# A change to a kernel

A Trainium2 kernel in Tile. Each change is traced through the code before it is run; then its result is given, and at the end why.

## The inputs

From the reference program:

~~~python
kernel_name = 'mk_adaln_attn_ffn_d1_seqx_r4_ac83b5'
~~~

The reference program's inputs, by name, type and shape:

~~~text
x: float32 [2, 1024, 256]
cond_8: float32 [2, 8]
L0_cond_W_base: float32 [256, 256]
L0_cond_b_base: float32 [256]
L0_cond_As: float32 [8, 16, 256]
L0_cond_Bs: float32 [8, 256, 16]
L0_attn_in_proj_w: float32 [1024, 256]
L0_attn_out_proj_w: float32 [256, 512]
L0_attn_conv_w_f: float32 [512, 4]
L0_attn_conv_b_f: float32 [512]
L0_attn_x_proj_w_f: float32 [48, 512]
L0_attn_dt_proj_w_f: float32 [512, 16]
L0_attn_dt_proj_b_f: float32 [512]
L0_attn_A_log_f: float32 [512, 16]
L0_attn_D_f: float32 [512]
L0_attn_conv_w_r: float32 [512, 4]
L0_attn_conv_b_r: float32 [512]
L0_attn_x_proj_w_r: float32 [48, 512]
L0_attn_dt_proj_w_r: float32 [512, 16]
L0_attn_dt_proj_b_r: float32 [512]
L0_attn_A_log_r: float32 [512, 16]
L0_attn_D_r: float32 [512]
L0_cond2_weight: float32 [8, 256, 256]
L0_cond2_mask: float32 [256, 256]
L0_cond2_bias: float32 [256]
L0_ffn_Wg: float32 [256, 8]
L0_ffn_bg: float32 [8]
L0_ffn_W1: float32 [8, 256, 1024]
L0_ffn_W2: float32 [8, 1024, 256]
L0_ffn_W3: float32 [8, 256, 1024]
~~~

## The kernel

This version passes the check below. Parts that the changes do not touch are left out, as marked.

~~~python
from contextlib import ExitStack
from functools import partial
import concourse.bass as bass
import concourse.tile as tile
from concourse import mybir
from concourse.bass import ds, ts
from concourse.masks import make_identity, make_upper_triangular
from concourse._compat import with_exitstack
F32 = mybir.dt.float32
BF16 = mybir.dt.bfloat16
I32 = mybir.dt.int32
AF = mybir.ActivationFunctionType
ALU = mybir.AluOpType
AX = mybir.AxisListType
PSUM = bass.MemoryType.PSUM
P = 128
B, L, DM = 2, 1024, 256
NT = B * L
DI, NS, DTR, DC = 512, 16, 16, 4
NE, HF = 8, 1024
TC = 512
KD = DM // P
KI = DI // P
KH = HF // P
NCH = L // TC
PADX = DC - 1
QW = 32
NI = P // QW
NG = NS // NI
NQ = DI // QW
LORA_SCALE = 2.0
NTC = NT // TC
NTT = NT // P
NBLK = 2 * NTT + NE - 1
FIRST = 8
WBUFS = 3
ROW_B, ROW_C, ROW_DT, XROWS = 0, 32, 64, 80
# ... lines 38 to 61 left out
):
    nc = tc.nc
    const = ctx.enter_context(tc.tile_pool(name="const", bufs=1))
    ident = const.tile([P, P], F32, name="ident")
    make_identity(nc, ident)
    xT = const.tile([P, KD, NT], F32, name="xT")
    xT_src = xT_in.rearrange("(k p) t -> p k t", p=P)
    wbotT = const.tile([P, B, KD, DM], F32, name="wbotT")
    c2_bias_sb = const.tile([P, KD], F32, name="c2_bias_sb")
    moe_dram = ctx.enter_context(tc.tile_pool(name="moe_dram", bufs=1, space=bass.MemoryType.DRAM))
    yrows = moe_dram.tile([NT + P, DM], F32, name="yrows")
    xrows = moe_dram.tile([NT + P, DM], F32, name="xrows")
    xrows0 = moe_dram.tile([L, DM], F32, name="xrows0")
    in_eff = const.tile([P, B, KD, 2 * DI], F32, name="in_eff")
    xp = const.tile([P, KI, L + 2 * PADX], F32, name="xp")
    wg_sb = const.tile([P, KD, NE], F32, name="wg_sb")
    bg_sb = const.tile([P, NE], F32, name="bg_sb")
    logits = const.tile([P, NTT, NE], F32, name="logits")
    consumed = const.tile([P, NE], F32, name="consumed")
    eid = const.tile([P, WBUFS + NBLK], F32, name="eid")
    ctl = const.tile([P, 2, NBLK], I32, name="ctl")
    pair = ctx.enter_context(tc.tile_pool(name="pair", bufs=2))
    small = ctx.enter_context(tc.tile_pool(name="small", bufs=2))
    mamba = ExitStack()
    dram = mamba.enter_context(tc.tile_pool(name="dram", bufs=2, space=bass.MemoryType.DRAM))
    mconst = mamba.enter_context(tc.tile_pool(name="mconst", bufs=1))
    in_bias = mconst.tile([P, 2 * KI], F32, name="in_bias")
    dirs = []
    for tag, (conv_w, conv_b, xprojT, dtprojT, dt_b, a_log, d_skip) in (("f", dir_f), ("r", dir_r)):
        dirs.append(
            dict(
                conv_w=mconst.tile([P, KI, DC], F32, name=f"conv_w_{tag}"),
                conv_b=mconst.tile([P, KI], F32, name=f"conv_b_{tag}"),
                xprojT=mconst.tile([P, KI, XROWS], F32, name=f"xprojT_{tag}"),
                dtprojT=mconst.tile([XROWS, DI], F32, name=f"dtprojT_{tag}"),
                dt_b=mconst.tile([P, KI], F32, name=f"dt_b_{tag}"),
                a=mconst.tile([P, NQ, NG], F32, name=f"a_{tag}"),
                d=mconst.tile([P, KI], F32, name=f"d_{tag}"),
                ddiag=mconst.tile([P, KI, P], F32, name=f"ddiag_{tag}"),
            )
        )
    def load_dir(rev):
        conv_w, conv_b, xprojT, dtprojT, dt_b, a_log, d_skip = (dir_f, dir_r)[rev]
        w = dirs[rev]
        nc.scalar.dma_start(w["conv_w"], conv_w.rearrange("(k p) c -> p k c", p=P))
        nc.scalar.dma_start(w["conv_b"], conv_b)
# ... lines 108 to 114 left out
        nc.scalar.dma_start(w["d"], d_skip)
    def ready_dir(rev):
        w = dirs[rev]
        nc.scalar.activation(w["a"], w["a"], AF.Exp)
        nc.gpsimd.tensor_scalar(w["a"], w["a"], -1.0, None, ALU.mult)
        for d in range(KI):
            nc.gpsimd.tensor_scalar(w["ddiag"][:, d, :], ident, w["d"][:, d : d + 1], None, ALU.mult)
    cdiag = mconst.tile([P, KI, DC, P], F32, name="cdiag")
    def conv_diagonals(rev, d):
        for k in range(DC):
            nc.gpsimd.tensor_scalar(
                cdiag[:, d, k, :], ident, dirs[rev]["conv_w"][:, d, k : k + 1], None, ALU.mult
            )
    with (
        tc.tile_pool(name="fold_sb", bufs=1) as fsb,
        tc.tile_pool(name="c2", bufs=1) as c2,
        tc.tile_pool(name="fold_ps", bufs=2, space=PSUM) as fps,
    ):
        w_baseT_sb = fsb.tile([P, KD, DM], F32, name="w_baseT_sb")
        asT_sb = fsb.tile([P, KD, P], F32, name="asT_sb")
        bsT_sb = fsb.tile([P, DM], F32, name="bsT_sb")
        crow_sb = fsb.tile([P, B], F32, name="crow_sb")
        b_base_sb = fsb.tile([P, KD], F32, name="b_base_sb")
        in_projT_sb = fsb.tile([P, KD, 2 * DI], F32, name="in_projT_sb")
# ... lines 139 to 152 left out
        as_ps = fps.tile([P, DM], F32, tag="w", name="as_ps")
        for k in range(KD):
            nc.tensor.transpose(as_ps[:, ts(k, P)], asT_sb[:, k, :], ident)
        as_sb = fsb.tile([P, DM], F32, name="as_sb")
        nc.vector.tensor_copy(as_sb, as_ps)
        bsT_w = fsb.tile([P, B, DM], F32, name="bsT_w")
        w_eff = fsb.tile([P, B, KD, DM], F32, name="w_eff")
        def effective(b):
# ... lines 161 to 163 left out
            for m in range(KD):
                pw = fps.tile([P, DM], F32, tag="w", name=f"pw_{b}_{m}")
# ... lines 166 to 174 left out
        def effective_in(b, n):
            for k in range(KD):
                pe = fps.tile([P, DI], F32, tag="e", name=f"pe_{b}_{k}_{n}")
                for m in range(KD):
                    nc.tensor.matmul(
                        pe,
                        w_eff[:, b, m, ts(k, P)],
                        in_projT_sb[:, m, ts(n, DI)],
                        start=(m == 0),
                        stop=(m == KD - 1),
                    )
                nc.vector.tensor_copy(in_eff[:, b, k, ts(n, DI)], pe)
        def bias_in(n):
            pib = fps.tile([P, KI], F32, tag="w", name=f"pib_{n}")
            for m in range(KI):
                for k in range(KD):
                    nc.tensor.matmul(
                        pib[:, m : m + 1],
                        in_projT_sb[:, k, ds(n * DI + m * P, P)],
                        b_base_sb[:, k : k + 1],
                        start=(k == 0),
                        stop=(k == KD - 1),
                    )
            nc.vector.tensor_copy(in_bias[:, ts(n, KI)], pib)
# ... lines 199 to 207 left out
        c2_w_sb = c2.tile([P, NE, KD, DM], F32, name="c2_w_sb")
        c2_m_sb = c2.tile([P, KD, DM], F32, name="c2_m_sb")
        y_sb = c2.tile([P, B * NE], F32, name="y_sb")
# ... lines 211 to 217 left out
        for b in range(B):
            wb = wbotT[:, b]
            for g in range(NE):
                y_bg = y_sb[:, b * NE + g : b * NE + g + 1]
                if g == 0:
                    nc.vector.tensor_scalar(wb, c2_w_sb[:, g], y_bg, None, ALU.mult)
                else:
                    nc.vector.scalar_tensor_tensor(wb, c2_w_sb[:, g], y_bg, wb, ALU.mult, ALU.add)
# ... lines 226 to 228 left out
    out_projT_sb = mconst.tile([P, KI, DM], F32, name="out_projT_sb")
# ... lines 230 to 240 left out
    fold = mconst.tile([P, QW], F32, name="fold")
# ... lines 242 to 245 left out
    hpool = mamba.enter_context(tc.tile_pool(name="hpool", bufs=4, **own))
    ring = mamba.enter_context(tc.tile_pool(name="ring", bufs=3, **own))
    ps_b = mamba.enter_context(tc.tile_pool(name="ps_b", bufs=1, space=PSUM, **own))
    ps_a = mamba.enter_context(tc.tile_pool(name="ps_a", bufs=2, space=PSUM, **own))
    ps_y = mamba.enter_context(tc.tile_pool(name="ps_y", bufs=1, space=PSUM, **own))
    ps_m = mamba.enter_context(tc.tile_pool(name="ps_m", bufs=1, space=PSUM, **own))
    order = []
    for b in range(B):
        order += [(b, 0, c) for c in range(NCH)] + [(b, 1, c) for c in reversed(range(NCH))]
    nblk = len(order)
    total = nblk * NQ
    starting = True
    turn_no = [0]
    def bank(name):
        turn_no[0] += 1
        if starting and turn_no[0] % 3:
            return ps_a.tile([P, TC], F32, tag="da", name=name)
        return ps_m.tile([P, TC], F32, tag="mm", name=name)
    nc.gpsimd.memset(xp[:, :, 0:PADX], 0.0)
    nc.gpsimd.memset(xp[:, :, PADX + L : L + 2 * PADX], 0.0)
    def project(ps, b, m, cols):
        for k in range(KD):
            nc.tensor.matmul(
                ps, in_eff[:, b, k, ts(m, P)], xT[:, k, cols], start=(k == 0), stop=(k == KD - 1)
            )
    def step(product, act=(), hold=1, vector=(), pool=(), then=()):
        return dict(
            product=product,
            act=list(act),
            hold=hold,
            vector=list(vector),
            pool=list(pool),
            then=list(then),
        )
    def step_in(b, c, m):
        box = {}
        def product():
            box["ps"] = bank(f"px_{b}_{c}_{m}")
            project(box["ps"], b, m, ds(b * L + c * TC, TC))
        def evict():
            nc.scalar.activation(
                xp[:, m, ds(PADX + c * TC, TC)],
                box["ps"],
                AF.Identity,
                bias=in_bias[:, m : m + 1],
            )
        return step(product, [evict])
    szs = {}
    def step_gate(i, m):
        b, rev, c = order[i]
        box = {}
        def product():
            if m == 0:
                szs[i] = pair.tile([P, KI, TC], F32, tag="sz", name=f"sz_{i}")
            box["ps"] = bank(f"pz_{i}_{m}")
            project(box["ps"], b, KI + m, ds(b * L + c * TC, TC))
        def evict():
            nc.scalar.activation(
                szs[i][:, m, :], box["ps"], AF.Identity, bias=in_bias[:, KI + m : KI + m + 1]
            )
        return step(product, [evict])
    blocks = {}
    def steps_prepare(i):
        b, rev, c = order[i]
        w = dirs[rev]
        nm = f"{b}_{rev}_{c}"
        blk = blocks[i] = {}
        blk["xc"] = xc = pair.tile([P, KI, TC], F32, tag="xc", name=f"xc_{nm}")
        out = []
        def conv(d):
            box = {}
            def product():
                box["ps"] = bank(f"pcv_{nm}_{d}")
                for k in range(DC):
                    off = c * TC + (2 * PADX - k if rev else k)
                    nc.tensor.matmul(
                        box["ps"],
                        cdiag[:, d, k, :],
                        xp[:, d, ds(off, TC)],
                        start=(k == 0),
                        stop=(k == DC - 1),
                    )
            def evict():
                done = nc.scalar.activation(
                    xc[:, d, :],
                    box["ps"],
                    AF.Silu if starting else AF.Identity,
                    bias=w["conv_b"][:, d : d + 1],
                )
                if starting and d == KI - 1:
                    exp_and_log_after(done)
            return step(product, [evict])
        def exp_and_log_after(done):
            with tc.issue_after(done.ins):
                nc.scalar.preload_act_table_set("natural_log_exp_and_others")
        def silus():
            if rev:
                nc.scalar.activation(szs[i], szs[i], AF.Silu)
            exp_and_log_after(nc.scalar.activation(xc, xc, AF.Silu))
        def x_proj():
            box = {}
            def product():
                box["ps"] = bank(f"pd_{nm}")
                for k in range(KI):
                    nc.tensor.matmul(
                        box["ps"][0:XROWS, :],
                        w["xprojT"][:, k, :],
                        xc[:, k, :],
                        start=(k == 0),
                        stop=(k == KI - 1),
                    )
            def evict():
                blk["xdbl"] = small.tile([XROWS, TC], F32, tag="xdbl", name=f"xdbl_{nm}")
                nc.scalar.copy(blk["xdbl"], box["ps"][0:XROWS, :])
            def write_c():
                blk["crow"] = dram.tile([NI, NG * TC], F32, tag="crow", name=f"crow_{nm}")
                nc.sync.dma_start(
                    blk["crow"].rearrange("i (s t) -> (i s) t", s=NG),
                    blk["xdbl"][ROW_C : ROW_C + NS, :],
                )
            def read_c(s):
                if s == 0:
                    blk["c4"] = pair.tile([P, NG, TC], F32, tag="c4", name=f"c4_{nm}")
                nc.sync.dma_start(
                    blk["c4"][:, s, :],
                    blk["crow"][:, ts(s, TC)].unsqueeze(1).to_broadcast([NI, QW, TC]),
                )
            reads = [partial(read_c, s) for s in range(NG)]
            return step(product, [evict], then=[write_c, None, *reads])
        def delta(d):
            box = {}
            def product():
                box["ps"] = bank(f"pt_{nm}_{d}")
                nc.tensor.matmul(
                    box["ps"],
                    w["dtprojT"][ROW_DT : ROW_DT + DTR, ts(d, P)],
                    blk["xdbl"][ROW_DT : ROW_DT + DTR, :],
                    start=True,
                    stop=True,
                )
                if d == 0:
                    blk["rows"] = dram.tile([2, DI, TC], F32, tag="rows", name=f"rows_{nm}")
            def tile_(tag):
                box[tag] = small.tile([P, TC], F32, tag=tag, name=f"{tag}_{nm}_{d}")
                return box[tag]
            bias = w["dt_b"][:, d : d + 1]
            adder = nc.vector if starting and d < 2 else nc.gpsimd
            def evict1():
                nc.scalar.activation(tile_("dt"), box["ps"], AF.Relu, bias=bias)
            def evict2():
                nc.scalar.activation(tile_("ev"), box["ps"], AF.Abs, bias=bias)
            def act1():
                nc.scalar.activation(box["ev"], box["ev"], AF.Exp, scale=-1.0)
            def act2():
                nc.scalar.activation(tile_("u"), box["ev"], AF.Identity, bias=1.0)
            def act3():
                nc.scalar.activation(tile_("av"), box["u"], AF.Ln)
            def act4():
                nc.scalar.activation(box["u"], box["u"], AF.Identity, bias=-1.0)
            def add1():
                adder.tensor_tensor(box["ev"], box["ev"], box["u"], ALU.subtract)
            def add2():
                adder.tensor_tensor(box["av"], box["av"], box["ev"], ALU.add)
            def add3():
                adder.tensor_tensor(box["dt"], box["dt"], box["av"], ALU.add)
            def add4():
                adder.tensor_tensor(box["u"], box["dt"], xc[:, d, :], ALU.mult)
            def write1():
                nc.sync.dma_start(blk["rows"][0, ts(d, P), :], box["dt"])
            def write2():
                blk["wrote"] = nc.sync.dma_start(blk["rows"][1, ts(d, P), :], box["u"])
                blk["written"] = d + 1
            return step(
                product,
                [evict1, evict2, act1, act2, act3, act4],
                hold=2,
                pool=[add1, add2, add3, add4],
                then=[write1, write2],
            )
        out += [conv(d) for d in range(KI)]
        if i + 1 < nblk and order[i + 1][1] != rev:
            out[-1]["pool"] += [partial(conv_diagonals, 1 - rev, d) for d in range(KI)]
        if not starting:
            out[-1]["act"].append(silus)
            out[-1]["hold"] = 2
        out.append(x_proj())
        out += [delta(d) for d in range(KI)]
        return out
    def step_out(i, m):
        b, rev, c = order[i]
        box = {}
        def product():
            assert (i, KI - 1) in taken
            box["ps"] = bank(f"po_{i}_{m}")
            for k in range(KI):
                nc.tensor.matmul(
                    box["ps"],
                    out_projT_sb[:, k, ts(m, P)],
                    ysums[c][:, k, :],
                    start=(k == 0),
                    stop=(k == KI - 1),
                )
        def evict():
            x_m = xT[:, m, ds(b * L + c * TC, TC)]
            nc.vector.tensor_tensor(x_m, x_m, box["ps"], ALU.add)
        return step(product, hold=0, vector=[evict])
    taken = set()
    states, ysums, hbs, spreads, das, quads = {}, {}, {}, {}, {}, {}
    def broadcast_b(i):
        b4 = blocks[i]["b4"] = ps_b.tile([P, NG, TC], F32, tag="b4", name=f"b4_{i}")
        for s in range(NG):
            nc.tensor.matmul(
                b4[:, s, :],
                sel[:, s].rearrange("n i c -> n (i c)"),
                blocks[i]["xdbl"][ROW_B : ROW_B + NS, :],
                start=True,
                stop=True,
            )
    def spread(j):
        i, g = divmod(j, NQ)
        rows = blocks[i]["rows"]
        assert blocks[i].get("written", 0) > g // NI, (i, g)
        out = []
        for w, tag in enumerate(("dt4", "dtx4")):
            t = ring.tile([P, TC], F32, tag=tag, name=f"{tag}_{j}")
            nc.sync.dma_start(
                t, rows[w, ts(g, QW), :].unsqueeze(0).to_broadcast([NI, QW, TC])
            )
            out.append(t)
        spreads[j] = out
    def decay(j, s):
        if j >= total:
            return
        i, g = divmod(j, NQ)
        da = das[j, s] = ps_a.tile([P, TC], F32, tag="da", name=f"da_{j}_{s}")
        a = dirs[order[i][1]]["a"]
        nc.scalar.activation(da, spreads[j][0], AF.Exp, scale=a[:, g, s : s + 1])
    def inject(j):
        i, g = divmod(j, NQ)
        b, rev, c = order[i]
        if i % NCH == 0 and g == 0:
            states[b, rev] = small.tile([P, NQ, NG], F32, tag="state", name=f"state_{i}")
        hb = hbs[j] = hpool.tile([P, NG, TC], F32, tag="hb", name=f"hb_{j}")
        nc.vector.tensor_tensor(
            hb,
            spreads[j][1].unsqueeze(1).to_broadcast([P, NG, TC]),
            blocks[i]["b4"],
            ALU.mult,
        )
    def scan(j, s):
        i, g = divmod(j, NQ)
        b, rev, c = order[i]
        turned = -1 if rev else 1
        h_s = hbs[j][:, s, ::turned]
        nc.vector.tensor_tensor_scan(
            h_s,
            das.pop((j, s))[:, ::turned],
            h_s,
            0.0 if i % NCH == 0 else states[b, rev][:, g, s : s + 1],
            ALU.mult,
            ALU.add,
        )
    def readout(j):
        i, g = divmod(j, NQ)
        b, rev, c = order[i]
        hb = hbs[j]
        if i % NCH != NCH - 1:
            nc.gpsimd.tensor_copy(states[b, rev][:, g, :], hb[:, :, 0 if rev else TC - 1])
        if j + 1 < total:
            nc.gpsimd.tensor_tensor(hb, hb, blocks[i]["c4"], ALU.mult)
            return
        for s in range(NG):
            eng = nc.vector if s == NG - 1 else nc.gpsimd
            eng.tensor_tensor(hb[:, s, :], hb[:, s, :], blocks[i]["c4"][:, s, :], ALU.mult)
    def add_states(group):
        i, g = divmod(group[0], NQ)
        b, rev, c = order[i]
        d = g // NI
        w, xc = dirs[rev], blocks[i]["xc"]
        if g % NI == 0:
            yp = quads[i] = ps_y.tile([P, TC], F32, tag="yp", name=f"yp_{i}_{d}")
            nc.tensor.matmul(
                yp, w["ddiag"][:, d, :], xc[:, d, :], start=True, stop=False, skip_group_check=True
            )
            if rev:
                nc.tensor.matmul(
                    yp, ident, ysums[c][:, d, :], start=False, stop=False, skip_group_check=True
# ... lines 533 to 548 left out
    def take(i, d):
        b, rev, c = order[i]
        if not rev and d == 0:
            ysums[c] = pair.tile([P, KI, TC], F32, tag="ysum", name=f"ysum_{i}")
        yp, ysum = quads[i], ysums[c]
        taken.add((i, d))
        if rev:
            nc.vector.tensor_tensor(ysum[:, d, :], szs[i][:, d, :], yp, ALU.mult)
        else:
            nc.scalar.copy(ysum[:, d, :], yp)
    outs, b_left = {}, []
    def last_out(m, ks):
        if m not in outs:
            if m == 0:
                outs[m] = ps_m.tile([P, TC], F32, tag="mm", name="po_last_0")
            else:
                b_left.append(ps_b.tile([P, NG, TC], F32, tag="b4", name="b_left"))
# ... lines 566 to 574 left out
    XT = in_eff[:, 0, :, 0:TC]
    xr = in_eff[:, 0, :, TC : 2 * TC].rearrange("p h (q m) -> p h q m", m=DM)
    NQC = TC // P
    NT0 = L // P
    def rows_product(px, t, m):
        for k in range(KD):
            nc.tensor.matmul(
                px,
                wbotT[:, t * TC // L, k, ts(m, P)],
                xT[:, k, ts(t, TC)],
                start=(k == 0),
                stop=(k == KD - 1),
            )
    def rows_evict(px, m):
        nc.scalar.activation(XT[:, m, :], px, AF.Identity, bias=c2_bias_sb[:, m : m + 1])
    def rows_sum(t, m):
        acc = xT[:, m, ts(t, TC)]
        nc.gpsimd.tensor_tensor(acc, acc, XT[:, m, :], ALU.add)
    def logits_product(plog):
        for q in range(NQC):
            for k in range(KD):
                nc.tensor.matmul(
                    plog[:, q, :],
                    XT[:, k, ts(q, P)],
                    wg_sb[:, k, :],
                    start=(k == 0),
                    stop=(k == KD - 1),
                )
    def logits_evict(plog, t):
        nc.vector.tensor_tensor(
            logits[:, ts(t, NQC), :], plog, bg_sb.unsqueeze(1).to_broadcast([P, NQC, NE]), ALU.add
        )
    def turn_rows(pt, h):
        for q in range(2):
            for k in range(KD):
                nc.tensor.transpose(pt[:, q, ts(k, P)], XT[:, k, ts(2 * h + q, P)], ident)
    def turn_evict(pt, h):
        nc.scalar.copy(xr[:, h], pt)
    def write_rows(t, h, eng):
        for dest in (xrows, xrows0)[: 2 if t < NCH else 1]:
            eng.dma_start(
                dest[ds(t * TC + h * 2 * P, 2 * P), :].rearrange("(q p) m -> p q m", p=P), xr[:, h]
            )
    def steps_rows(t):
        def banked(shape, product, evict, nm):
            box = {}
            def start():
                n = 1
                for k in shape[1:]:
                    n *= k
                ps = bank(nm)[:, 0:n]
                if len(shape) == 3:
                    ps = ps.rearrange("p (a b) -> p a b", a=shape[1])
                box["ps"] = ps
                product(ps)
            return start, lambda: evict(box["ps"])
        out = []
        for m in range(KD):
# ... lines 633 to 635 left out
            sums = [partial(rows_sum, t, k) for k in range(KD)] if m == KD - 1 else []
            out.append(step(start, [evict], pool=sums))
        start, evict = banked([P, NQC, NE], logits_product, partial(logits_evict, t=t), f"plog_{t}")
        out.append(step(start, hold=0, vector=[evict]))
        for h in range(2):
            start, evict = banked(
                [P, 2, DM], partial(turn_rows, h=h), partial(turn_evict, h=h), f"pxr_{t}_{h}"
            )
            out.append(step(start, [evict], then=[partial(write_rows, t, h, nc.sync)]))
        return out
    col = const.tile([P, P], F32, name="col")
    col128 = const.tile([P, NBLK], F32, name="col128")
    rank = const.tile([P, NE], F32, name="rank")
    place = const.tile([P, 3], F32, name="place")
    tilenum = const.tile([P, NTT], F32, name="tilenum")
    ones = const.tile([P, P], BF16, name="ones")
    earlier = const.tile([P, P], BF16, name="earlier")
    def routing_constants():
        def iota(t, pattern, base=0, per_partition=0):
            nc.gpsimd.iota(
                t,
                pattern=pattern,
                base=base,
                channel_multiplier=per_partition,
                allow_small_or_imprecise_dtypes=True,
            )
# ... lines 662 to 666 left out
        iota(place[:, 1:2], [[0, 1]], base=NT + P, per_partition=1)
        nc.gpsimd.memset(place[:, 2:3], 0.0)
        make_upper_triangular(nc, earlier, val=1.0, diag=False)
        nc.gpsimd.memset(ones, 1.0)
        nc.gpsimd.tensor_tensor(earlier, earlier, ones, ALU.subtract)
        nc.gpsimd.memset(eid[:, 0:WBUFS], -1.0)
    gates_of, index_of = {}, {}
    def routing(ph, f32, bf16, hoff):
# ... lines 675 to 677 left out
        V = nc.vector
        E = nc.gpsimd if ph == 0 else V
        G = [P, nt, NE]
        def tiles(flat_, **sizes):
            names = " ".join(sizes)
            return flat_.rearrange(f"p ({names}) -> p {names}", **sizes)
# ... lines 684 to 689 left out
        seg = tiles(f32(NE * nt), e=NE, t=nt)
        nc.gpsimd.memset(seg, 1.0)
        nc.gpsimd.memset(seg[:, :, 0:1], 0.0)
        rank_b = rank.unsqueeze(1).to_broadcast(G)
        def argmax(i, logit):
            top, hot = tops[:, i], hots[:, i]
            return [
                lambda: V.tensor_reduce(top, logit, AX.X, ALU.max),
                lambda: V.tensor_tensor(
                    hot, logit, top.unsqueeze(2).to_broadcast(G), ALU.is_equal
                ),
                lambda: V.tensor_tensor(hot, hot, rank_b, ALU.mult),
                lambda: V.tensor_reduce(win, hot, AX.X, ALU.max),
                lambda: V.tensor_tensor(hot, rank_b, win.unsqueeze(2).to_broadcast(G), ALU.is_equal),
            ]
# ... lines 705 to 718 left out
        ]
        r["exp"] = [lambda: nc.scalar.activation(g2, g2, AF.Exp)]
        r["denominator"] = [lambda: E.tensor_scalar(g1, g2, 1.0, None, ALU.add)]
        r["inverse"] = [lambda: nc.vector.reciprocal(g1, g1)]
        vals = tiles(bf16(5 * n2), c=5, n=n2)
        rest = f32(n2)
        flat = gates.rearrange("p i t -> p (i t)")
        def number(i):
            return lambda: E.tensor_copy(vals[:, 0, ts(i, nt)], tilenum[:, 0:nt])
# ... lines 728 to 752 left out
        box = {}
        def rank_product(ps):
            box["rank"] = ps[:, 0 : npairs + NE]
            pr = ps[:, 0:npairs]
            nc.tensor.matmul(
                pr, ones, cum.rearrange("p e t -> p (e t)"), start=True, stop=False
            )
            nc.tensor.matmul(
                pr, earlier, picked.rearrange("p e t -> p (e t)"), start=False, stop=True
            )
            nc.tensor.matmul(
                ps[:, npairs : npairs + NE], ones, cum[:, :, nt - 1], start=True, stop=True
            )
        r["rank"] = rank_product
        r["rank_out"] = [lambda: nc.scalar.copy(ranked, box["rank"])]
        K = nt
# ... lines 769 to 771 left out
        FB = [P, NE, K]
# ... lines 773 to 793 left out
        ET = [P, NE, nt]
        r["places"] = [lambda: V.tensor_tensor(starts, ends, per, ALU.subtract)]
        if ph == 0:
            r["places"] += [
                lambda: V.tensor_scalar(lo, starts, float(nb), float(P), ALU.min, ALU.mult),
                lambda: V.tensor_scalar(hi, ends, float(nb), float(P), ALU.min, ALU.mult),
                lambda: V.tensor_tensor(consumed, hi, lo, ALU.subtract),
                lambda: V.tensor_scalar(lo, starts, float(P), None, ALU.mult),
            ]
        else:
            r["places"] += [
                lambda: V.tensor_scalar(lo, starts, float(P), None, ALU.mult),
                lambda: V.tensor_tensor(lo, lo, consumed, ALU.subtract),
            ]
# ... lines 808 to 823 left out
        OK = [P, n2, nb + 1]
# ... lines 825 to 842 left out
        after = tiles(f32(nb * NE), k=nb, e=NE)
        AB = [P, nb, NE]
        cols = ds(WBUFS + j0, nb)
        r["experts"] = [
# ... lines 847 to 852 left out
            lambda: V.tensor_reduce(eid[:, cols], after, AX.X, ALU.add),
            lambda: V.tensor_scalar(eid[:, cols], eid[:, cols], float(NE - 1), None, ALU.min),
            lambda: V.tensor_copy(ctl[:, 0, ds(j0, nb)], eid[:, cols]),
            lambda: V.tensor_tensor(
# ... lines 857 to 860 left out
        PARTS = 4
        HV = [P, n2 // PARTS, 5, nb]
        def values(part):
            return lambda: E.tensor_tensor(
                hv[:, part],
                hot[:, part].unsqueeze(2).to_broadcast(HV),
                vals[:, :, part].rearrange("p c n -> p n c").unsqueeze(3).to_broadcast(HV),
                ALU.mult,
            )
        r["values"] = [values(ts(k, n2 // PARTS)) for k in range(PARTS)]
        def places_hot(i):
            if ph == 0:
                return [
                    partial(
# ... lines 875 to 877 left out
                        off[:, i * nt + k : i * nt + k + 1],
                        None,
                        ALU.is_equal,
                    )
                    for k in range(nt)
                ]
            HO = [P, nt, P]
# ... lines 885 to 895 left out
        def slots_product(ps):
            box["slots"] = ps[:, 0 : 5 * nb]
            for n in range(n2):
                nc.tensor.matmul(
                    box["slots"],
                    hoff[n // nt][:, n % nt, :],
                    hv[:, n].rearrange("p c k -> p (c k)"),
                    start=(n == 0),
                    stop=(n == n2 - 1),
                )
        r["slots"] = slots_product
        r["slots_out"] = [lambda: nc.scalar.copy(slots, box["slots"])]
        gate = gates_of[ph] = const.tile([P, nb], F32, name=f"gate_{ph}")
        index = index_of[ph] = const.tile([P, nb], I32, name=f"index_{ph}")
# ... lines 910 to 925 left out
    def slot_of(j):
        ph = int(j >= FIRST)
        return ph, j - ph * FIRST
    def gather(j, xg):
        ph, k = slot_of(j)
        nc.gpsimd.indirect_dma_start(
            out=xg,
            out_offset=None,
            in_=xrows if ph else xrows0,
            in_offset=bass.IndirectOffsetOnAxis(ap=index_of[ph][:, k : k + 1], axis=0),
        )
# ... lines 937 to 946 left out
    def load_first(part):
        if not first_expert:
            first_expert.append(nc.sync.value_load(ctl[0:1, 0, 0:1], min_val=0, max_val=NE - 1))
        e = ds(first_expert[0], 1)
        w1_sb, w3_sb, w2_sb = wbufs[0]
# ... lines 952 to 961 left out
    def load_weights(j):
        if j < WBUFS:
            wbufs.append(
                (
                    pair.tile([P, KD, HF], F32, tag="sz", name=f"w1_{j}"),
                    pair.tile([P, KD, HF], F32, tag="xc", name=f"w3_{j}"),
                    pair.tile([P, KH, DM], F32, tag="c4", name=f"w2_{j}"),
# ... lines 969 to 978 left out
    with tc.high_priority():
        last = []
        for st in [step_in(0, 0, m) for m in range(KI)] + steps_prepare(0):
            st["product"]()
            for f in st["act"] + st["pool"]:
                f()
            if st["pool"]:
                for f in st["then"]:
                    f()
            else:
                last += [f for f in st["then"] if f]
            if blocks[0].get("written") == 2 and last:
                with tc.issue_after(blocks[0]["wrote"].ins):
                    for f in last:
# ... lines 993 to 996 left out
    def background(i):
        b, rev, c = order[i]
        new = [k for k in range(1, nblk) if order[k][0] != order[k - 1][0]]
        first = [step_in(0, 1, m) for m in range(KI)] if i == 0 else []
        out = [step_out(i - 1, m) for m in range(KD)] if i and order[i - 1][1] else []
        between = []
        if i + 1 in new:
            between += [step_in(b + 1, 1, m) for m in range(KI)]
        if i + 2 in new:
            between += [step_in(b + 1, 0, m) for m in range(KI)]
        if i + 2 < nblk and order[i + 2][1]:
            between += [step_gate(i + 2, m) for m in range(KI)]
        if i + 1 == nblk:
            return t00[2:] + out + [rank_step] + t11 + [None, slot_step]
        *conv, x_proj, d0, d1, d2, d3 = steps_prepare(i + 1)
        assert len(conv) == KI
        deltas = [d0, d1, d2, d3]
        tail = []
        if i + 3 == nblk:
            tail = t01[:2]
        elif i + 2 == nblk:
            between, tail = t01[2:] + t00[:1], t00[1:2]
        rest = [None, x_proj]
        for st in deltas:
            rest += [st, between.pop(0) if between else None]
        return first + conv[:2] + out + conv[2:] + rest + between + tail
    t01, t00, t11 = (steps_rows(t) for t in (1, 0, NCH + 1))
    extra = {}
    def beside(i, g, **what):
        at = extra.setdefault(i * NQ + g, dict(sp=[], act=[], vector=[], pool=[]))
        for k, fs in what.items():
            at[k] += fs
    beside(5, 0, pool=[routing_constants])
    r0 = {}
    def route_first():
        slots = [
            small.tile([P, TC], F32, tag=tag, name=f"route_{tag}") for tag in ("dt", "ev", "u")
        ]
        free = [0] * len(slots)
        def f32(n):
            k = next(k for k in range(len(slots)) if free[k] + n <= TC)
            free[k] += n
            return slots[k][:, free[k] - n : free[k]]
        half = small.tile([P, 2 * TC], BF16, tag="av", name="route_av")
        used = [0]
        def bf16(n):
            used[0] += n
            assert used[0] <= 2 * TC
            return half[:, used[0] - n : used[0]]
        hoff = [
            small.tile([P, NT0, P], BF16, tag=tag, name=f"hoff_0_{tag}") for tag in ("dt", "ev")
        ]
        r0.update(routing(0, f32, bf16, hoff))
        r0["xg"] = small.tile([P, 2, DM], F32, tag="u", name="xg_first")
        halves = small.tile([P, 2, DM], F32, tag="av", name="zeros")
        nc.gpsimd.memset(halves[:, 0, :], 0.0)
        r0["zeros"] = halves[:, 0, :]
        r0["xs"] = halves[:, 1, :].rearrange("p (k t) -> p k t", k=KD)
    def zero(t0, n):
        nc.sync.dma_start(
            yrows[ds(t0 * P, n * P), :].rearrange("(t p) m -> p t m", p=P),
            r0["zeros"].unsqueeze(1).to_broadcast([P, n, DM]),
        )
    def zero_spare():
        nc.sync.dma_start(xrows[NT : NT + P, :], r0["zeros"])
        zero(NTT, 1)
    def run(*keys):
        def f():
            for k in keys:
                for g in r0[k]:
                    g()
        return [f]
    def run_rank():
        return r0["rank"](bank("prank"))
    def run_slots():
        return r0["slots"](bank("pslot"))
    rank_step = step(run_rank, run("rank_out"))
    slot_step = step(run_slots, run("slots_out"))
    last_block = nblk - 1
    for k in range(4):
        beside(last_block, 1 + k, sp=[partial(zero, k * NTT // 4, NTT // 4)])
    beside(last_block, 5, sp=[zero_spare])
    beside(last_block, 0, act=[route_first])
    beside(last_block, 1, vector=run("first"))
    beside(last_block, 2, vector=run("second"))
    beside(last_block, 3, vector=run("picked", "cum"))
    beside(last_block, 4, act=run("exp"))
    beside(last_block, 5, pool=run("denominator"))
    beside(last_block, 6, vector=run("inverse", "counts", "ends"))
    beside(last_block, 7, vector=run("places"), pool=run("gates"))
    beside(last_block, 8, vector=run("blocks"))
    beside(last_block, 9, vector=run("experts"), pool=run("hot_0"))
    beside(last_block, 10, pool=run("hot_1", "values"))
    beside(last_block, 13, pool=run("index") + [lambda: gather(0, r0["xg"][:, 0, :])])
    beside(last_block, 14, pool=[lambda: gather(1, r0["xg"][:, 1, :])])
    for k in range(4):
        beside(last_block, 11 + k, sp=[partial(load_first, k)])
    beside(last_block, 14, sp=[lambda: load_weights(1)])
    traced = nc.cur_bb.bb.instructions
    pinned = {}
    def pin(start):
        no_sync = mybir.DependencyInfo(
            mybir.DependencyClass.NoSync, mybir.DependencyReason.DATA
        )
        for ins in traced[start:]:
            if ins.engine in pinned:
                tc.add_manual_dep(ins, pinned[ins.engine], no_sync, reason="in order")
            pinned[ins.engine] = ins.name
    AHEAD = 2
    ACT_CAP, POOL_CAP = 4, 2
    steps, held = [], 0
    act_q, pool_q, vec_q, takes, sp_q = [], [], [], {}, {}
    def begin(st):
        nonlocal held
        st["product"]()
        held = st["hold"] + len(st["vector"])
        for k, f in enumerate(st["act"]):
            act_q.append((f, k < st["hold"], st if k == len(st["act"]) - 1 else None))
        vec_q.extend(st["vector"])
    def after_act(j, st):
        if st["pool"]:
            pool_q.extend((f, st if k == len(st["pool"]) - 1 else None) for k, f in enumerate(st["pool"]))
        else:
            after_pool(j, st)
    def after_pool(j, st):
        for k, f in enumerate(st["then"]):
            if f:
                sp_q.setdefault(j + (1 if st["pool"] else 1 + k), []).append(f)
    mark = len(traced)
    broadcast_b(0)
    for j in range(AHEAD):
        spread(j)
    decay(0, 0)
    decay(0, 1)
    pin(mark)
    for j in range(total):
        mark = len(traced)
        i, g = divmod(j, NQ)
        if g == 0:
            steps += background(i)
        for f in sp_q.pop(j, ()):
            f()
        if j + AHEAD < total:
            spread(j + AHEAD)
        more = extra.pop(j, dict(sp=[], act=[], vector=[], pool=[]))
        for f in more["sp"]:
            f()
        inject(j)
        acts = []
        if ("act", j) in takes:
            acts.append((takes.pop(("act", j)), False, None))
        while act_q and len(acts) < ACT_CAP:
            acts.append(act_q.pop(0))
        for f, frees, st in acts:
            f()
            held -= frees
            if st:
                after_act(j, st)
        for f in more["act"]:
            f()
        if g == NQ - 1 and i + 1 < nblk:
            broadcast_b(i + 1)
        if steps and not held:
            st = steps.pop(0)
            if st:
                begin(st)
        if j and g % 2 == 0:
            add_states((j - 2, j - 1))
            i0, g0 = divmod(j - 2, NQ)
            if g0 % NI == NI - 2:
                rev0 = order[i0][1]
                takes["vec" if rev0 else "act", j + 1 if rev0 else j + 2] = partial(
                    take, i0, g0 // NI
                )
        if j + KD >= total:
            last_out(j + KD - total, range(KI - 1))
        for s in range(NG):
            scan(j, s)
            decay(j + (s + 2) // NG, (s + 2) % NG)
            if s == 1 and ("vec", j) in takes:
                takes.pop(("vec", j))()
            elif s == NG - 2:
                for f in more["vector"]:
                    f()
            elif s == NG - 1 and vec_q:
                vec_q.pop(0)()
                held -= 1
        for f, st in [pool_q.pop(0) for _ in range(min(POOL_CAP, len(pool_q)))]:
            f()
            if st:
                after_pool(j, st)
        for f in more["pool"]:
            f()
        readout(j)
        pin(mark)
    assert not (steps or act_q or pool_q or vec_q or sp_q or extra or takes)
    NH = HF // TC
    def hidden(j, n, xs, pa, pb, h):
        w1_sb, w3_sb, _ = wbufs[j % WBUFS]
        for w_sb, ps in ((w1_sb, pa), (w3_sb, pb)):
            for k in range(KD):
                nc.tensor.matmul(
                    ps, xs[:, k, :], w_sb[:, k, ts(n, TC)], start=(k == 0), stop=(k == KD - 1)
                )
        nc.scalar.activation(h, pa, AF.Silu)
        nc.vector.tensor_tensor(h, h, pb, ALU.mult)
    mark = len(traced)
    last_t = NTC - NCH
    add_states((total - 2, total - 1))
    xg = r0["xg"][:, 0, :]
    nc.vector.tensor_scalar(xg, xg, gates_of[0][:, 0:1], None, ALU.mult)
    pt = b_left[0][:, 0, 0:DM].rearrange("p (k t) -> p k t", k=KD)
    for k in range(KD):
# ... lines 1210 to 1212 left out
    h_first = small.tile([P, TC], F32, tag="dt", name="h_0_0")
# ... lines 1214 to 1221 left out
    work = ctx.enter_context(tc.tile_pool(name="work", bufs=2, **own))
    gath = ctx.enter_context(tc.tile_pool(name="gath", bufs=6, **own))
    moe = ctx.enter_context(tc.tile_pool(name="moe", bufs=1, **own))
    ps_ab = ctx.enter_context(tc.tile_pool(name="ps_ab", bufs=2, space=PSUM, **own))
    ps_t = ctx.enter_context(tc.tile_pool(name="ps_t", bufs=2, space=PSUM, **own))
    ps_o = ctx.enter_context(tc.tile_pool(name="ps_o", bufs=2, space=PSUM, **own))
    def scale(j):
        ph, k = slot_of(j)
        xg = coming[j]
        nc.vector.tensor_scalar(xg, xg, gates_of[ph][:, k : k + 1], None, ALU.mult)
    def turn(j):
        xg = coming.pop(j)
        pt = ps_t.tile([P, KD, P], F32, tag="t", name=f"pxs_{j}")
        for k in range(KD):
            nc.tensor.transpose(pt[:, k, :], xg[:, ts(k, P)], ident)
        xs = work.tile([P, KD, P], F32, tag="xs", name=f"xs_{j}")
        nc.vector.tensor_copy(xs, pt)
        return xs
    def first_layer(j, n, xs):
        pa = ps_ab.tile([P, TC], F32, tag="pa", name=f"pA_{j}_{n}")
        pb = ps_ab.tile([P, TC], F32, tag="pb", name=f"pB_{j}_{n}")
        h = work.tile([P, TC], F32, tag=f"h{n}", name=f"h_{j}_{n}")
        hidden(j, n, xs, pa, pb, h)
        return h
    def turn_hidden(j, h):
        hT = work.tile([P, KH, P], F32, tag="hT", name=f"hT_{j}")
        per = TC // P
        for n in range(NH):
            pt = ps_t.tile([P, per, P], F32, tag="t", name=f"phT_{j}_{n}")
            for k in range(per):
                nc.tensor.transpose(pt[:, k, :], h[n][:, ts(k, P)], ident)
            copy = nc.scalar.copy if n % 2 == 0 else nc.vector.tensor_copy
            copy(hT[:, ts(n, per), :], pt)
        return hT
    def second_layer(j, hT):
        w2_sb = wbufs[j % WBUFS][2]
        po = ps_o.tile([P, DM], F32, tag="po", name=f"pO_{j}")
        for k in range(KH):
            nc.tensor.matmul(po, hT[:, k, :], w2_sb[:, k, :], start=(k == 0), stop=(k == KH - 1))
        y = work.tile([P, DM], F32, tag="y", name=f"y_{j}")
        nc.scalar.copy(y, po)
        ph, k = slot_of(j)
        nc.gpsimd.indirect_dma_start(
            out=yrows,
            out_offset=bass.IndirectOffsetOnAxis(ap=index_of[ph][:, k : k + 1], axis=0),
            in_=y,
            in_offset=None,
            compute_op=ALU.add,
        )
    GATHERS = 3
    coming = {1: r0["xg"][:, 1, :]}
    def fetch(j):
        coming[j] = gath.tile([P, DM], F32, tag="xg", name=f"xg_{j}")
        gather(j, coming[j])
    made = []
    def made_of(dtype, n):
        made.append(moe.tile([P, n], dtype, name=f"route_{len(made)}"))
        return made[-1]
    hoff = [moe.tile([P, NTT, P], BF16, name=f"hoff_1_{i}") for i in range(2)]
    r1 = routing(1, partial(made_of, F32), partial(made_of, BF16), hoff)
    def rank_1():
        r1["rank"](ps_o.tile([P, NE * NTT + NE], F32, tag="po", name="prank_1"))
    def slots_1():
        r1["slots"](ps_o.tile([P, 5 * (NBLK - FIRST)], F32, tag="po", name="pslot_1"))
# ... lines 1286 to 1299 left out
    ]
    assert 3 * (FIRST - GATHERS - 1) + 1 == len(slices)
    def route(j):
        if j and slices:
            for f in slices.pop(0):
                f()
    mark = len(traced)
    for j in range(2, GATHERS):
        fetch(j)
    xs, before = r0["xs"], None
    for j in range(NBLK):
        if j + 1 < NBLK:
            scale(j + 1)
        h = [first_layer(j, 0, xs) if j else h_first]
        route(j)
        hT = turn_hidden(j - 1, before) if j else None
        for n in range(1, NH):
            h.append(first_layer(j, n, xs))
        if not j:
            for m in range(KD):
                px = ps_t.tile([P, TC], F32, tag="t", name=f"pX_{last_t}_{m}")
# ... lines 1321 to 1328 left out
        if not j:
            plog = ps_o.tile([P, NQC, NE], F32, tag="po", name=f"plog_{last_t}")
            logits_product(plog)
            logits_evict(plog, last_t)
            for k in range(2):
                pt = ps_t.tile([P, 2, DM], F32, tag="t", name=f"pxr_{last_t}_{k}")
# ... lines 1335 to 1344 left out
        before = h
    second_layer(NBLK - 1, turn_hidden(NBLK - 1, before))
    pin(mark)
    yrs = [pair.tile([P, L // P, DM], F32, tag="ysum", name=f"yr_{b}") for b in range(B)]
# ... lines 1349 to 1351 left out
    for t in range(NTC):
        yr = yrs[t // NCH][:, ts(t % NCH, NQC), :]
        for m in range(KD):
            pt = ps_ab.tile([P, TC], F32, tag="pa" if m == 0 else "pb", name=f"pyT_{t}_{m}")
# ... lines 1356 to 1360 left out
def kernel(**inputs):
# ... lines 1362 to 1365 left out
    def rows(v):
        return np.reshape(v, (-1, P)).T
# ... lines 1368 to 1401 left out
    for name, v in laid.items():
        v = np.ascontiguousarray(v)
        arrays[f"in_{name}_dram"] = v
        ap[name] = nc.dram_tensor(
            f"in_{name}_dram", v.shape, mybir.dt.from_np(v.dtype), kind="ExternalInput"
        ).ap()
    out = nc.dram_tensor("out_0_dram", (DM, NT), F32, kind="ExternalOutput").ap()
# ... lines 1409 to 1423 left out
~~~

## The check

Each version is built for the chip and then run in the instruction-level simulator with its race detector on. The run must end, and the outputs must be finite and agree with the reference within bounds. A version can fail by a data race, a semaphore race, a deadlock, NaN or inf, wrong values, a read of memory that it has not written, or a refusal by the build. The simulator fills memory that was never written with NaN and refuses most reads of bytes that still belong to an earlier tile. Tile gives a tile its slot at its first write; tiles of one tag take their slots in the order in which the code first writes them, while other ready work may be reordered; a deadlock over slots is found when the kernel is built.

## Change 1, to the kernel above

~~~diff
--- before.py
+++ after.py
@@ -338,13 +338,25 @@
         def exp_and_log_after(done):
             with tc.issue_after(done.ins):
                 nc.scalar.preload_act_table_set("natural_log_exp_and_others")
-        def silus():
-            if rev:
-                nc.scalar.activation(szs[i], szs[i], AF.Silu)
-            exp_and_log_after(nc.scalar.activation(xc, xc, AF.Silu))
+        def silu(v, tag):
+            box = {}
+            def act1():
+                box["e"] = small.tile([P, TC], F32, tag=tag, name=f"silu_{tag}_{nm}")
+                nc.scalar.activation(box["e"], v, AF.Exp, scale=-1.0)
+            def act2():
+                nc.scalar.activation(box["e"], box["e"], AF.Ln, bias=1.0)
+            def act3():
+                nc.scalar.activation(box["e"], box["e"], AF.Exp, scale=-1.0)
+            def multiply():
+                nc.gpsimd.tensor_tensor(v, v, box["e"], ALU.mult)
+                blk["silus"] = blk.get("silus", 0) + 1
+            return [act1, act2, act3], multiply
+        def also(st, acts, multiply):
+            st.setdefault("also", []).append(step(None, acts, pool=[multiply]))
         def x_proj():
             box = {}
             def product():
+                assert starting or blk["silus"] >= (KI + 2 if rev else KI)
                 box["ps"] = bank(f"pd_{nm}")
                 for k in range(KI):
                     nc.tensor.matmul(
@@ -423,12 +435,21 @@
                 then=[write1, write2],
             )
         out += [conv(d) for d in range(KI)]
+        if not starting:
+            tags = ("ev", "u", "av", "dt")
+            for d, tag in enumerate(tags):
+                acts, multiply = silu(xc[:, d, :], tag)
+                out[d]["act"] += acts
+                out[d]["pool"].append(multiply)
+                if rev and d in (1, 2):
+                    also(out[d], *silu(szs[i][:, d - 1, :], tags[d - 1]))
+            out[-1]["hold"] = len(out[-1]["act"])
         if i + 1 < nblk and order[i + 1][1] != rev:
             out[-1]["pool"] += [partial(conv_diagonals, 1 - rev, d) for d in range(KI)]
-        if not starting:
-            out[-1]["act"].append(silus)
-            out[-1]["hold"] = 2
         out.append(x_proj())
+        if rev:
+            for d in (2, 3):
+                also(out[-1], *silu(szs[i][:, d, :], tags[d]))
         out += [delta(d) for d in range(KI)]
         return out
     def step_out(i, m):
@@ -1103,15 +1124,17 @@
                 tc.add_manual_dep(ins, pinned[ins.engine], no_sync, reason="in order")
             pinned[ins.engine] = ins.name
     AHEAD = 2
-    ACT_CAP, POOL_CAP = 4, 2
+    ACT_CAP, POOL_CAP = 6, 2
     steps, held = [], 0
     act_q, pool_q, vec_q, takes, sp_q = [], [], [], {}, {}
     def begin(st):
         nonlocal held
         st["product"]()
         held = st["hold"] + len(st["vector"])
-        for k, f in enumerate(st["act"]):
-            act_q.append((f, k < st["hold"], st if k == len(st["act"]) - 1 else None))
+        for one in [st, *st.get("also", ())]:
+            for k, f in enumerate(one["act"]):
+                frees = one is st and k < st["hold"]
+                act_q.append((f, frees, one if k == len(one["act"]) - 1 else None))
         vec_q.extend(st["vector"])
     def after_act(j, st):
         if st["pool"]:
~~~

### Trace

1. Hunks in order.
 - Hunk 1 removes `silus` (one Silu over `szs[i]`, one over `xc`, and the table preload after it). It adds `silu(v, tag)`: Exp, Ln with `bias=1.0`, Exp into a `small` tile `[P, TC]`, then a Pool multiply in place. It also adds `also`, and an assert in x_proj's `product` on `blk["silus"]`.
 - Hunk 2 hangs these chains on the conv steps (tags ev, u, av, dt), two gate chains on convs 1 and 2 and two on x_proj when `rev`. It sets the last conv's `hold` to 4.
 - Hunk 3 changes `ACT_CAP` from 4 to 6, and `begin` queues the "also" acts after the step's own.

2. Arithmetic. exp(-ln(1+exp(-v))) is the sigmoid, and v times it is silu(v). An infinite exp(-v) would need v below about -88. The gate and conv values come from projections whose input scale is not printed, so this stays a small residual risk. Cancellation does not arise, since ln(1+e) only loses bits where it is near zero and the sigmoid is near 1.

3. Operand legality. `nc.gpsimd.tensor_tensor(v, v, box["e"], ALU.mult)` has `xc`/`szs` in pair and `e` in small, all SBUF and fp32; the Trainium skill's PSUM page bars Pool only from PSUM. A float `bias=1.0` already appears in `act2`. Exp, Ln, Identity, Abs and Relu are what the block phase already uses after the preload of `natural_log_exp_and_others`. Starting convs keep Silu and their own `exp_and_log_after`, so that helper still has its caller. Legal.

4. Does the assert hold, block 1 (rev 0, prepared in block 0)? Steps are in0-3 at j=0-3, conv0-3 begun at 4-7. Acts of conv0 run at j=5 (four, within the cap), and its multiply in the same iteration. At j=6 a forward take plus four acts is five. conv3's acts run at 8, its multiply first in the pool queue, with four diagonals behind. silus=4 at j=8. None pops at 8 and x_proj begins at 9: 4 >= 4.

5. Deadlines for block 1. x_proj evicts at 10, so `write_c` goes at 11 and the four reads at 13, 14, 15, 16; the first use of `c4` is `readout(16)`, after the pop at 16. d0 begins at 10, its six acts run at 11, adds at 11 and 12 (diagonals ended at 10), written=1 at 13. `spread(16)` at j=14 asks for more than 0. `broadcast_b(1)` at 15 finds `xdbl`. d1 is written at 15, d2 at 17, d3 at 19, before spreads at 18, 22, 26.

6. Block 2 (rev 1), the harder case. d3 and the last gate spill to 16 and 17; conv0 begins at 18, conv1 at 19 with 7 acts queued.
 - j=20: six acts, one left; conv2 begins (8 queued).
 - j=21: six acts, conv3 begins (6 queued); the pool runs sz0 and conv2's multiply, silus=4.
 - j=22: a take plus five acts; `held` falls from 4 to 1, so nothing begins; sz1 gives 5.
 - j=23: the last act, conv3's multiply, silus=6; None pops.
 - j=24: x_proj begins, 6 >= 6.
 - j=25: evict, sz2's three, two of sz3; d0 begins. At 27 d0's acts end, adds at 27 and 28, written=1 at 29, before `spread(32)` at 30. c4 reads come at 28-31.
 Written 2, 3, 4 come at 31, 33, 35, against spreads at 34, 38, 42. Met.

7. Block 3 (rev 1, prepared in block 2). conv0 begins at 33, conv3 at 36; at 37 all six acts run. Pool order is sz1, conv3's multiply, then four diagonals: silus=6 at 37, x_proj at 38. sz2's multiply waits behind diagonals to 40, which is only needed by a take in block 3 (j=53).

8. Blocks 4 and 5. Background(3) has two step_outs: conv0 48, conv1 49, out0 50. The assert `(i, KI - 1) in taken` asks for `take(2, 3)`, set for ("vec", 49): met. conv3 begins at 53, silus=4 at 54, x_proj 55, d0 written at 59. Block 5 runs conv0 64, outs 66 and 67 (take at 65), conv3 69, silus=4 at 70 (multiply ahead of diagonals), x_proj 71, written=1 at 75. These also hold.

9. Blocks 6 and 7. conv0 begins at 80; with the take at 82 the queue reaches 9, conv3 begins at 83 and ends at 85, where silus=6; x_proj at 86, d0 written at 91 against 94. Block 7 has conv0 at 97 after the two rows steps, silus=6 at 101, x_proj 102. d3 begins at 109 and all its acts run at 110, `write2` at 112.

10. Can `route_first` at j=112 catch a later tile of dt, ev, u or av and block it for good? d3 is the last user, with first writes at 110; its write2 is in the sp queue at 112, popped before the acts of 112. The routing tiles come after everything in these tags. No cycle there.

11. Slots of `small`, two per tag. For each new first write it is enough that the tile two back finished earlier in the trace. ev in block 2: conv0 at 19, sz0 at 20 (multiply 21), d0 at 26, d1 at 28. u: conv1 at 20, sz1 at 21, where two back is the previous d3 whose write2 is at 19. In block 3, sz1's u is at 36, previous d3's write at 35. dt: sz3 at 25 (multiply 26), d0 at 26 has conv3's dt two back (multiply 23), d1 at 28 has sz3's. av: sz2's multiply at 40 precedes d1's av. Every slot wait points backward in trace order, and the pinned per-engine orders do as well, so no circle forms. The tile shape and tags match existing ones, so the pool does not grow.

12. Do the removed waits matter? `silus` ordered x_proj after ACT; now Pool writes `xc` in place and PE reads it. Tile tracks accesses to the tile, so x_proj waits on the multiplies emitted earlier. For gates, the chain on `szs[i]` follows that block's gate evictions: szs[2]'s last gate is evicted at 18, its chains start at 20. The takes of block 2 on vector start at 37, after the last multiply at 26.

13. Banks: `ps_m` has one slot. conv(d+1)'s product is emitted after conv(d)'s evict, since `frees` covers the evict and `held` must be zero. "also" acts never touch PSUM.

14. The final assert wants all queues empty: block 7 prepares nothing more, and the larger cap drains faster. add_states, background's helpers and steps_rows are partly left out, but the diff does not alter them.

15. Weighing: no fault found. The riskiest new access is x_proj's read of `xc` after Pool's in-place multiplies; `assert starting or blk["silus"] >= (KI + 2 if rev else KI)` holds in every block, and it makes the multiplies precede the read. A residual doubt is numeric range. The forecast is a pass.

Verdict before the run: it passes the check (chance of passing: 86 in 100).

### Result

The version passed the check. It also gave the right result on a Trainium2 chip.

## Why change 1 passed

A near version read memory that it had not written, or went out of bounds:

~~~text
RuntimeError: Attempt to read data for sbuf tensor logits_75 (id: 14) accessed memory that's partially uninitialized
~~~

From that version to this one:

~~~diff
--- before.py
+++ after.py
@@ -352,8 +352,10 @@
                 blk["silus"] = blk.get("silus", 0) + 1
             return [act1, act2, act3], multiply
+        def also(st, acts, multiply):
+            st.setdefault("also", []).append(step(None, acts, pool=[multiply]))
         def x_proj():
             box = {}
             def product():
-                assert starting or blk["silus"] == (2 * KI if rev else KI)
+                assert starting or blk["silus"] >= (KI + 2 if rev else KI)
                 box["ps"] = bank(f"pd_{nm}")
                 for k in range(KI):
@@ -435,13 +437,18 @@
         out += [conv(d) for d in range(KI)]
         if not starting:
-            for d, tag in enumerate(("ev", "u", "av", "dt")):
-                for v in [xc[:, d, :]] + ([szs[i][:, d, :]] if rev else []):
-                    acts, multiply = silu(v, tag)
-                    out[d]["act"] += acts
-                    out[d]["pool"].append(multiply)
+            tags = ("ev", "u", "av", "dt")
+            for d, tag in enumerate(tags):
+                acts, multiply = silu(xc[:, d, :], tag)
+                out[d]["act"] += acts
+                out[d]["pool"].append(multiply)
+                if rev and d in (1, 2):
+                    also(out[d], *silu(szs[i][:, d - 1, :], tags[d - 1]))
             out[-1]["hold"] = len(out[-1]["act"])
         if i + 1 < nblk and order[i + 1][1] != rev:
             out[-1]["pool"] += [partial(conv_diagonals, 1 - rev, d) for d in range(KI)]
         out.append(x_proj())
+        if rev:
+            for d in (2, 3):
+                also(out[-1], *silu(szs[i][:, d, :], tags[d]))
         out += [delta(d) for d in range(KI)]
         return out
@@ -1125,6 +1132,8 @@
         st["product"]()
         held = st["hold"] + len(st["vector"])
-        for k, f in enumerate(st["act"]):
-            act_q.append((f, k < st["hold"], st if k == len(st["act"]) - 1 else None))
+        for one in [st, *st.get("also", ())]:
+            for k, f in enumerate(one["act"]):
+                frees = one is st and k < st["hold"]
+                act_q.append((f, frees, one if k == len(one["act"]) - 1 else None))
         vec_q.extend(st["vector"])
     def after_act(j, st):
~~~

The tightest place is the end of the background list. In the last block `run("first")` executes at j=113 at `elif s == NG - 2`, and it reduces `logits` (its list is among the lines left out; the printed `argmax` and the message point to it). The step `t00[2]` writes the missing part through `logits_evict`, popped only at `elif s == NG - 1 and vec_q`. That step must therefore begin by j=112.

In this version block 7's conv0 begins at 97 and conv3 at 100. Its queue of six drains at 101, the None pops there and x_proj begins at 102. The remaining steps fill 103 to 111 and `t00[2]` begins at 112, with no iteration to spare.

In the near version every reverse conv carries seven acts. At 101 only two of conv3's seven have run, so `held` is still 5; the None pops at 102 and x_proj begins at 103. `t00[2]` slips to 113, after "first" in that iteration, which fits the message "logits_75 ... partially uninitialized". The line that keeps this right is `for one in [st, *st.get("also", ())]:` with `frees = one is st and k < st["hold"]`, together with two gate chains moved behind x_proj. The rule is Tile's: it follows the traced order, so a read traced before its write gets no wait for it.

The trace in hindsight. The forecast was right, but the deciding margin was not examined. The begin times in steps 4 to 9 recount correctly: 97 for block 7's conv0, 101 for silus=6, 102 for x_proj and 109 for d3. Step 9 stopped at `write2`; three iterations after d3 begins, `t00[2]` must begin, at 112, for the logits read at 113. Step 14 looked only at whether the queues empty. Step 15 named x_proj's read of `xc` as riskiest, while the read of `logits` has zero slack. Steps 9 and 10 are false on `write2`: d0's last act runs at 105, so Pool, at two adds an iteration, runs d3's add3 and add4 only at 112, after `route_first`, and `write2` comes at 113. Step 10's conclusion survives, because each first write printed at 112 is the first new one of its tag and takes a slot of d2, whose last write is at 111. Step 7 also names the wrong take: sz2 is read by `take(3, 2)` at 61, not at 53, which only adds slack. The pass settles step 2's doubt about numeric range for these inputs. Step 14 set `steps_rows` aside as unaltered, yet its `t00[2]` is the step whose start time decides.

To carry over. When a change adds acts or holds to a hand-paced step queue, follow the delay to the last step of the list and compare it with every consumer pinned to a fixed iteration, including the order inside that iteration.
